# A change to a kernel

A Trainium2 kernel in raw Bass. Each change is traced through the code before it is run; then its result is given, and at the end why.

## The inputs

From the reference program:

~~~python
kernel_name = 'mk_seq_postln_d2_jaxref_r4_7f2bab'
~~~

The reference program's inputs, by name, type and shape:

~~~text
L0_attn_x: float32 [4, 1024, 256]
L0_attn_w_qkv: float32 [768, 256]
L0_attn_w_out: float32 [256, 256]
L0_ffn_W_r: float32 [256, 256]
L0_ffn_W_k: float32 [256, 256]
L0_ffn_W_v: float32 [256, 256]
L0_ffn_mu_r: float32 [256]
L0_ffn_mu_k: float32 [256]
L1_attn_Wq: float32 [256, 256]
L1_attn_bq: float32 [256]
L1_attn_Wk: float32 [256, 256]
L1_attn_bk: float32 [256]
L1_attn_Wv: float32 [256, 256]
L1_attn_bv: float32 [256]
L1_attn_Wo: float32 [256, 256]
L1_attn_bo: float32 [256]
L1_attn_random_features: float32 [16, 64]
L1_ffn_ln1_g: float32 [256]
L1_ffn_ln1_b: float32 [256]
L1_ffn_Wqkv: float32 [256, 768]
L1_ffn_Wproj: float32 [256, 256]
L1_ffn_ln2_g: float32 [256]
L1_ffn_ln2_b: float32 [256]
L1_ffn_Wgate: float32 [256, 8]
L1_ffn_W1: float32 [8, 256, 1024]
L1_ffn_b1: float32 [8, 1024]
L1_ffn_W2: float32 [8, 1024, 256]
L1_ffn_b2: float32 [8, 256]
~~~

## The kernel

This version passes the check below. Parts that the changes do not touch are left out, as marked.

~~~python
from collections import namedtuple
from contextlib import ExitStack
import numpy as np
import concourse.bass as bass
from concourse import mybir
ALU = mybir.AluOpType
ACT = mybir.ActivationFunctionType
AX = mybir.AxisListType
F32 = mybir.dt.float32
BF16 = mybir.dt.bfloat16
U32 = mybir.dt.uint32
P = 128
B, T, D = 4, 1024, 256
NT = T // P
NC = D // P
H, HD = 16, 16
HG = 4
NG = H // HG
WINDOW = 64
HALF = HD // 2
SCALE = HD ** -0.5
SLOTS = 6
KS = SLOTS * HD
KM = KS + 3
WQ = P + WINDOW
E_, F_, TOPK = 8, 1024, 2
N = B * T
CAP = 2 * N // E_
NF = F_ // P
CT = CAP // P
NEG = -2.0 ** 100
EPS = 1e-5
BANK = 512
FILLING = 2
DROPPED = 65536.0
def named(things):
    return namedtuple("Named", list(things))(*things.values())
def semaphores(nc, ctx, prefix, names):
    made = {n: ctx.enter_context(nc.semaphore(f"{prefix}_{n}")) for n in names.split()}
    return named(dict(made, all=[h for n, h in made.items() if not n.endswith("_gathered")]))
def clear(nc, sems):
    with nc.Block() as block:
        @block.gpsimd
        def _(pool):
            for s in sems.all:
                pool.sem_clear(s)
def dve_chain(dve, sem):
    count = [0]
    def link(ins):
        count[0] += 1
        ins.then_inc(sem, 1)
        dve.wait_ge(sem, count[0])
    return link
START_WINDOWED = ((-1.0, -0.5), (-0.85, -0.4), (-0.5, 0.0), 0.0)
START_CAUSAL = ((-1.0, -0.6), (-0.85, -0.2), (-0.5, 0.0), 0.0)
class Script:
    RING = 4
# ... lines 58 to 88 left out
        first = START_WINDOWED if windowed else START_CAUSAL
# ... lines 90 to 99 left out
        self.order, self.bank, self.after = {}, {}, {}
# ... lines 101 to 114 left out
        self.first = {}
# ... lines 116 to 125 left out
    def heads_in_bank(x, w):
        return u.psum[:, plan.bank[x], 0:2 * WQ].rearrange("p (h w) -> p h w", h=2)[:, :, 0:w]
    def turned(x):
        return u.tr_spare if plan.spare[x] else u.tr
# ... lines 130 to 137 left out
        def _(sp):
            for g in range(NG):
                sp.wait_ge(s.tr_read, order[("rows", g)] + 1)
                for j in range(3):
                    sp.dma_start(u.qk[g % 3][KS + j:KS + j + 1, 0:HG, :].rearrange("o h (t q) -> o (h t) q", q=P),
                                 u.mrow[32 * j:32 * j + 32, :]).then_inc(s.m_rows, 16)
            sp.wait_ge(s.m_rows, 48 * NG)
# ... lines 145 to 245 left out
        def _(act):
            for h in range(2):
                for c in range(NC):
                    act.wait_ge(s.xt_ready, 2 * h + c + 1)
                    if windowed:
                        act.activation(u.xt[:, c, BANK * h:BANK * h + BANK], u.psum[:, 2 * c + h, :], ACT.Copy
                                       ).then_inc(s.xt_read, 1)
                    else:
                        act.activation(u.xt[:, c, BANK * h:BANK * h + BANK], u.psum[:, 2 * c + h, :], ACT.Identity,
                                       scale=u.ln1g[:, c:c + 1], bias=u.ln1b[:, c:c + 1]).then_inc(s.xt_read, 1)
            for x in plan.steps:
                kind, g = x[:2]
                n = order.get(x)
                if kind == "exp":
                    t, (heads, a, e) = x[2:]
                    act.wait_ge(s.exp_ready, n + 1)
                    if plan.first[x[:3]] == x and NT * g + t >= 2:
                        back = divmod(NT * g + t - 2, NT)
                        act.wait_ge(s.pv_done, plan.last_values[back] + 1)
                    if windowed:
                        w = min(WQ, T - P * t)
                        act.activation(u.probs[t % 2][:, heads[0]:heads[0] + 2, 0:w], heads_in_bank(x, w),
                                       ACT.Exp, scale=SCALE).then_inc(s.exp_done, 1)
                    else:
                        act.activation(u.probs[t % 2][:, heads[0], a:e], u.psum[:, plan.bank[x], 0:e - a],
                                       ACT.Exp, scale=SCALE).then_inc(s.exp_done, 1)
                elif kind in ("high", "mid") and g < FILLING:
                    act.wait_ge(s.cut, order[x] + 1)
                    for d, y in repeats(4 * g + x[2])[kind == "mid"]:
                        ins = act.activation(d, y, ACT.Copy)
                    if kind == "mid":
                        ins.then_inc(s.repeated, 1)
                elif kind == "turn":
                    t = x[2]
                    act.wait_ge(s.tr_ready, n + 1)
                    act.activation(u.qk[g % 3][0:KS, :, P * t:P * t + P], turned(x)[0:KS, :, :], ACT.Copy
                                   ).then_inc(s.tr_read, 1)
                elif kind == "rows":
                    act.wait_ge(s.tr_ready, n + 1)
                    if g:
                        act.wait_ge(s.m_rows, 48 * g)
                    act.activation(u.mrow[0:KS, :], u.tr[0:KS, 0, :], ACT.Copy).then_inc(s.tr_read, 1)
                elif kind == "collect":
                    act.wait_ge(s.pv_done, plan.last_values[(g, NT - 1)] + 1)
                    if g:
                        act.wait_ge(s.out_ready, 2 * g)
                    act.activation(u.ot_sb[:, :], u.ot[:, :], ACT.Copy).then_inc(s.o_read, 1)
# ... lines 293 to 385 left out
        def _(pool):
            for i in range(4 * FILLING, 4 * NG):
                pool.wait_ge(s.cut, order[("high", i // 4, i % 4)] + 1)
                for d, x in repeats(i)[0]:
                    pool.tensor_copy(d, x)
                pool.wait_ge(s.cut, order[("mid", i // 4, i % 4)] + 1)
                for d, x in repeats(i)[1]:
                    ins = pool.tensor_copy(d, x)
                ins.then_inc(s.repeated, 1)
    clear(nc, s)
ATT_SEMS = ("xt_ready xt_read pj_ready pj_read cut repeated tr_ready tr_read "
            "max_ready max_read m_parts m_rows exp_ready exp_done pv_done o_read out_ready out_read chain")
def constants():
# ... lines 399 to 401 left out
    def by_tile(x):
        return np.tile(x.reshape(NT, P, HD).transpose(1, 0, 2), HG).astype(np.float32)
# ... lines 404 to 419 left out
def sbuf(nc, ctx, made, name, shape, dtype=F32):
    made[name] = ctx.enter_context(nc.sbuf_tensor(f"b_{name}", shape, dtype))
# ... lines 422 to 446 left out
    psum = u["psum"]
# ... lines 448 to 451 left out
def norm_stats(dve, y, u, tiles):
    for t in tiles:
        ins = dve.bn_stats(u.bn[:, t, :], y[:, t, :])
    return ins
def norm_variance(dve, link, u, s):
    for t in range(NT):
        ins = dve.bn_aggr(u.mv[:, t, :], u.bn[:, t, :])
    link(ins)
    dve.tensor_scalar(u.var[:, :], u.mv[:, :, 1], EPS, None, ALU.add).then_inc(s.var_ready, 1)
def norm_root(act, u, s, k):
    act.wait_ge(s.var_ready, k + 1)
    act.activation(u.lnv[:, :], u.var[:, :], ACT.Ln).then_inc(s.ln_done, 1)
    act.wait_ge(s.ln_done, k + 1)
    act.activation(u.root[:, :], u.lnv[:, :], ACT.Exp, scale=-0.5).then_inc(s.root_ready, 1)
def norm_apply(dve, link, y, out, u, s, k, half_ready=None):
    dve.wait_ge(s.root_ready, k + 1)
    link(dve.tensor_tensor(u.nt[:, :], u.root[:, :], u.root[:, :], ALU.mult))
    link(dve.tensor_tensor(u.nt[:, :], u.nt[:, :], u.var[:, :], ALU.mult))
    link(dve.tensor_scalar(u.nt[:, :], u.nt[:, :], -0.5, 1.5, ALU.mult, ALU.add))
    link(dve.tensor_tensor(u.rstd[:, :], u.root[:, :], u.nt[:, :], ALU.mult))
    for t in range(NT):
        ins = dve.tensor_scalar(out[:, t, :], y[:, t, :], u.mv[:, t, 0:1], u.rstd[:, t:t + 1],
                                ALU.subtract, ALU.mult)
        if half_ready is not None and t % 4 == 3:
            ins.then_inc(half_ready, 1)
    return ins
NORM_SEMS = " var_ready ln_done root_ready chain "
def turn_tiles(pe, src, u, s, half_ready=None, taken=0):
    for h in range(2):
        if half_ready is not None:
            pe.wait_ge(half_ready, h + 1)
        if h == 0 and taken:
            pe.wait_ge(s.taken, taken)
        for c in range(NC):
            for t in range(4):
                ins = pe.transpose(u.psum[:, 2 * c + h, P * t:P * t + P], src[:, 4 * h + t, P * c:P * c + P], u.id32[:, :])
            ins.then_inc(s.turned, 1)
def take_turned(act, dst, u, s, k, gain=None, offset=None):
    for h in range(2):
        for c in range(NC):
            act.wait_ge(s.turned, 4 * k + 2 * h + c + 1)
            d = dst[:, c, BANK * h:BANK * h + BANK]
            if gain is None:
                act.activation(d, u.psum[:, 2 * c + h, :], ACT.Copy).then_inc(s.taken, 1)
            else:
                act.activation(d, u.psum[:, 2 * c + h, :], ACT.Identity, scale=gain[:, c:c + 1],
                               bias=offset[:, c:c + 1]).then_inc(s.taken, 1)
def pair_product(pe, bank, lhs, rhs, k):
    for t in range(2):
# ... lines 501 to 504 left out
def bank_pair(u, bank):
    return u.psum[:, bank, :].rearrange("p (t d) -> p t d", t=2)
def pair(x, k):
    return x[:, 2 * k:2 * k + 2, :].rearrange("p t d -> p (t d)")
POST0_SEMS = ("turned taken pj_ready y_done x1_ready mix_r mix_k r_ready r_low r_exp r_plus k_ready k_low k_done "
              "v_ready v_done sum_done") + NORM_SEMS
def scatter_slots(pool, u, slots_dram, gathered):
    for k in range(TOPK):
        for t in range(NT):
            pool.indirect_dma_start(
                out=slots_dram, out_offset=bass.IndirectOffsetOnAxis(ap=u.write_at[:, k, t:t + 1], axis=0),
                in_=u.token[:, t:t + 1], in_offset=None, bounds_check=E_ * CAP - 1, oob_is_err=False
            ).then_inc(gathered, 16)
def mixing(nc, u, s, slots_dram, slots_gathered):
    with nc.Block() as block:
        @block.gpsimd
        def _(pool):
            scatter_slots(pool, u, slots_dram, slots_gathered)
        @block.tensor
        def _(pe):
            turn_tiles(pe, u.o, u, s)
            for k in range(4):
                if k % 2 == 0:
                    pe.wait_ge(s.taken, k + 2)
                if k >= 2:
                    pe.wait_ge(s.y_done, k - 1)
                pair_product(pe, u.psum[:, 4 + k % 2, :], u.xt, u.wout, k).then_inc(s.pj_ready, 1)
            turn_tiles(pe, u.src, u, s, half_ready=s.x1_ready)
            for k in range(4):
                if k % 2 == 0:
                    pe.wait_ge(s.mix_r, k + 2)
                if k >= 2:
                    pe.wait_ge(s.r_low, k - 1)
                pair_product(pe, u.psum[:, 4 + k % 2, :], u.xr, u.wr, k).then_inc(s.r_ready, 1)
            for h in range(2):
                pe.wait_ge(s.mix_k, 2 * h + 2)
                for c in range(NC):
                    for a in range(NC):
                        ins = pe.matmul(u.psum[:, 2 * c + h, :], u.wk0[:, a, P * c:P * c + P],
                                        u.xk[:, a, BANK * h:BANK * h + BANK], start=(a == 0), stop=(a == NC - 1))
                    ins.then_inc(s.k_ready, 1)
            for k in range(4):
                if k % 2 == 0:
                    pe.wait_ge(s.k_done, k + 2)
                if k >= 2:
                    pe.wait_ge(s.v_done, k - 1)
                pair_product(pe, u.psum[:, 6 + k % 2, :], u.xt, u.wv0, k).then_inc(s.v_ready, 1)
        @block.scalar
        def _(act):
            take_turned(act, u.xt, u, s, 0)
            norm_root(act, u, s, 0)
            take_turned(act, u.x1t[:, :, 1:T + 1], u, s, 1)
            for k in range(4):
                act.wait_ge(s.r_low, k + 1)
                act.activation(pair(u.r, k), pair(u.r, k), ACT.Exp, scale=-1.0).then_inc(s.r_exp, 1)
                act.wait_ge(s.r_exp, k + 1)
                act.activation(pair(u.r, k), pair(u.r, k), ACT.Identity, bias=u.one[:, :]).then_inc(s.r_plus, 1)
            for h in range(2):
                for c in range(NC):
                    act.wait_ge(s.k_ready, 2 * h + c + 1)
                    act.activation(pair(u.y, 2 * c + h), u.psum[:, 2 * c + h, :], ACT.Relu).then_inc(s.k_low, 1)
            norm_root(act, u, s, 1)
        @block.vector
        def _(dve):
            link = dve_chain(dve, s.chain)
            dve.memset(u.x1t[:, :, 0:1], 0.0)
            for k in range(4):
                dve.wait_ge(s.pj_ready, k + 1)
                dve.tensor_tensor(pair(u.y, k), u.psum[:, 4 + k % 2, :], pair(u.src, k), ALU.add).then_inc(s.y_done, 1)
                dve.wait_ge(s.y_done, k + 1)
                ins = norm_stats(dve, u.y, u, (2 * k, 2 * k + 1))
            link(ins)
            norm_variance(dve, link, u, s)
            norm_apply(dve, link, u.y, u.src, u, s, 0, half_ready=s.x1_ready)
            def low(k):
                dve.wait_ge(s.r_ready, k + 1)
                dve.tensor_scalar(pair(u.r, k), u.psum[:, 4 + k % 2, :], -87.0, None, ALU.max).then_inc(s.r_low, 1)
            def mix(h, out, mu, done):
                span = slice(BANK * h, BANK * h + BANK)
                for c in range(NC):
                    dve.scalar_tensor_tensor(out[:, c, span], u.dx[:, c, span], mu[:, c:c + 1], u.x1t[:, c, span],
                                             ALU.mult, ALU.add).then_inc(done, 1)
            for h in range(2):
                dve.wait_ge(s.taken, 4 + 2 * h + 2)
                link(dve.tensor_tensor(u.dx[:, :, BANK * h:BANK * h + BANK], u.x1t[:, :, BANK * h + 1:BANK * h + BANK + 1],
                                       u.x1t[:, :, BANK * h:BANK * h + BANK], ALU.subtract))
                mix(h, u.xr, u.mur, s.mix_r)
            low(0)
            mix(0, u.xk, u.muk, s.mix_k)
            low(1)
            mix(1, u.xk, u.muk, s.mix_k)
            low(2)
            low(3)
            for k in range(4):
                dve.wait_ge(s.r_plus, k + 1)
                link(dve.reciprocal(pair(u.r, k), pair(u.r, k)))
                h, c = divmod(k, NC)
                dve.wait_ge(s.k_low, k + 1)
                dve.wait_ge(s.mix_k, 4)
                dve.tensor_tensor(u.xt[:, c, BANK * h:BANK * h + BANK], pair(u.y, 2 * c + h), u.psum[:, 2 * c + h, :],
                                  ALU.mult).then_inc(s.k_done, 1)
            dve.wait_ge(s.k_done, 4)
            for k in range(4):
                dve.wait_ge(s.v_ready, k + 1)
                dve.tensor_tensor(pair(u.r, k), u.psum[:, 6 + k % 2, :], pair(u.r, k), ALU.mult).then_inc(s.v_done, 1)
                dve.wait_ge(s.v_done, k + 1)
                dve.tensor_tensor(pair(u.y, k), pair(u.r, k), pair(u.src, k), ALU.add).then_inc(s.sum_done, 1)
                dve.wait_ge(s.sum_done, k + 1)
                ins = norm_stats(dve, u.y, u, (2 * k, 2 * k + 1))
            link(ins)
            norm_variance(dve, link, u, s)
            link(norm_apply(dve, link, u.y, u.src, u, s, 1))
    clear(nc, s)
LIN_SEMS = ("turned taken q_ready q_min q_exp q_done k_ready k_add k_min k_exp k_done v_ready v_done kv_ready kvm_done "
            "m_ready m_done a_ready a_done out_ready y_done res_ready") + NORM_SEMS
def linear_attention(nc, u, s):
    with nc.Block() as block:
        @block.tensor
        def _(pe):
            turn_tiles(pe, u.src, u, s)
            pe.wait_ge(s.taken, 4)
            for c in range(NC):
                for h in range(2):
                    for a in range(NC):
                        ins = pe.matmul(u.psum[:, 2 * c + h, :], u.wq1[:, a, P * c:P * c + P],
                                        u.xt[:, a, BANK * h:BANK * h + BANK], start=(a == 0), stop=(a == NC - 1))
                    ins.then_inc(s.q_ready, 1)
            for k in range(4):
                if k >= 2:
                    pe.wait_ge(s.k_add, k - 1)
                    pe.wait_ge(s.v_done, k - 1)
                pair_product(pe, u.psum[:, 4 + k % 2, :], u.xt, u.wk1, k).then_inc(s.k_ready, 1)
                pair_product(pe, u.psum[:, 6 + k % 2, :], u.xt, u.wv1, k).then_inc(s.v_ready, 1)
            pe.wait_ge(s.k_done, 4)
            pe.wait_ge(s.v_done, 4)
            for c in range(NC):
                for t in range(NT):
                    ins = pe.matmul(u.psum[:, 4, P * c:P * c + P], u.o[:, t, P * c:P * c + P], u.y[:, t, P * c:P * c + P],
                                    start=(t == 0), stop=(t == NT - 1))
            ins.then_inc(s.kv_ready, 1)
            pe.wait_ge(s.kvm_done, 1)
            for c in range(NC):
                ins = pe.matmul(u.psum[:, 5, P * c:P * c + P], u.kvm[:, c, :], u.bg[:, :], start=True, stop=True)
            ins.then_inc(s.m_ready, 1)
            pe.wait_ge(s.m_done, 1)
            for c in range(NC):
                ins = pe.matmul(u.psum[:, 6, D * c:D * c + D], u.mt[:, c, :], u.wo1[:, c, :], start=True, stop=True)
            ins.then_inc(s.a_ready, 1)
            pe.wait_ge(s.a_done, 1)
            pe.wait_ge(s.q_done, 4)
            for k in range(4):
                pair_product(pe, u.psum[:, k, :], u.phq, u.am, k).then_inc(s.out_ready, 1)
        @block.scalar
        def _(act):
            take_turned(act, u.xt, u, s, 0)
            for j in range(4):
                act.wait_ge(s.q_min, j + 1)
                d = (slice(None), j // 2, slice(BANK * (j % 2), BANK * (j % 2) + BANK))
                act.activation(u.qexp[d], u.qexp[d], ACT.Exp).then_inc(s.q_exp, 1)
            for k in range(4):
                act.wait_ge(s.k_min, k + 1)
                act.activation(pair(u.o, k), pair(u.o, k), ACT.Exp).then_inc(s.k_exp, 1)
            act.wait_ge(s.m_ready, 1)
            act.activation(u.mt[:, :, :].rearrange("p c x -> p (c x)"), u.psum[:, 5, 0:D], ACT.Copy).then_inc(s.m_done, 1)
            act.wait_ge(s.a_ready, 1)
            act.activation(u.am[:, :, :].rearrange("p c x -> p (c x)"), u.psum[:, 6, :], ACT.Copy).then_inc(s.a_done, 1)
            norm_root(act, u, s, 0)
            norm_root(act, u, s, 1)
        @block.gpsimd
        def _(pool):
            pool.wait_ge(s.turned, 4)
            pool.tensor_tensor(u.src[:, :, :], u.src[:, :, :], u.bo[:, :].unsqueeze(1).broadcast_to([P, NT, D]),
                               ALU.add).then_inc(s.res_ready, 1)
        @block.vector
        def _(dve):
            link = dve_chain(dve, s.chain)
            def span(j):
                return (slice(None), j // 2, slice(BANK * (j % 2), BANK * (j % 2) + BANK))
            for j in range(4):
                dve.wait_ge(s.q_ready, j + 1)
                dve.tensor_scalar(u.qexp[span(j)], u.psum[:, j, :], u.bq[:, j // 2:j // 2 + 1], 0.0, ALU.add, ALU.min
                                  ).then_inc(s.q_min, 1)
            for k in range(4):
                dve.wait_ge(s.k_ready, k + 1)
                dve.tensor_tensor(u.kx[:, 2 * k:2 * k + 2, :], bank_pair(u, 4 + k % 2),
                                  u.bk[:, :].unsqueeze(1).broadcast_to([P, 2, D]), ALU.add).then_inc(s.k_add, 1)
                dve.wait_ge(s.k_add, k + 1)
                dve.tensor_scalar(pair(u.o, k), pair(u.kx, k), 0.0, None, ALU.min).then_inc(s.k_min, 1)
                dve.wait_ge(s.v_ready, k + 1)
                dve.tensor_tensor(u.y[:, 2 * k:2 * k + 2, :], bank_pair(u, 6 + k % 2),
                                  u.bv[:, :].unsqueeze(1).broadcast_to([P, 2, D]), ALU.add).then_inc(s.v_done, 1)
                dve.wait_ge(s.q_exp, k + 1)
                dve.scalar_tensor_tensor(u.phq[span(k)], u.psum[:, k, :], u.bq_plus[:, k // 2:k // 2 + 1],
                                         u.qexp[span(k)], ALU.add, ALU.max).then_inc(s.q_done, 1)
            for k in range(4):
                dve.wait_ge(s.k_exp, k + 1)
                dve.scalar_tensor_tensor(pair(u.o, k), pair(u.kx, k), 1.0, pair(u.o, k), ALU.add, ALU.max
                                         ).then_inc(s.k_done, 1)
            dve.wait_ge(s.kv_ready, 1)
            dve.tensor_tensor(u.kvm[:, :, :], u.psum[:, 4, 0:D].rearrange("p (c x) -> p c x", c=NC),
                              u.blocks[:, :].unsqueeze(1).broadcast_to([P, NC, P]), ALU.mult).then_inc(s.kvm_done, 1)
            dve.wait_ge(s.res_ready, 1)
            dve.wait_ge(s.kv_ready, 1)
            for k in range(4):
                dve.wait_ge(s.out_ready, k + 1)
                dve.tensor_tensor(pair(u.y, k), u.psum[:, k, :], pair(u.src, k), ALU.add).then_inc(s.y_done, 1)
                dve.wait_ge(s.y_done, k + 1)
                ins = norm_stats(dve, u.y, u, (2 * k, 2 * k + 1))
            link(ins)
            norm_variance(dve, link, u, s)
            link(norm_apply(dve, link, u.y, u.x3, u, s, 0))
            link(norm_stats(dve, u.x3, u, range(NT)))
            norm_variance(dve, link, u, s)
            link(norm_apply(dve, link, u.x3, u.src, u, s, 1))
    clear(nc, s)
ROUTE_SEMS = ("turned taken pj_ready y_done x4_ready z_ready z_out lg_ready shifted exp_done mask_ready pos_ready "
              "src_in slots_gathered") + NORM_SEMS
def route(nc, b, u, s, x_dram, z_dram, x4_dram):
    with nc.Block() as block:
        @block.sync
        def _(sp):
            sp.dma_start(u.src[:, :, :], x_dram[bass.ds((b + 1) % B, 1), :, :].rearrange("o (t p) d -> p (o t) d", p=P)
                         ).then_inc(s.src_in, 16)
            sp.wait_ge(s.z_ready, 2)
            sp.dma_start(z_dram[bass.ds(b * T, T), :].rearrange("(t p) d -> p t d", p=P), u.z[:, :, :]
                         ).then_inc(s.z_out, 16)
            sp.wait_ge(s.x4_ready, 1)
            sp.dma_start(x4_dram[bass.ds(b * T, T), :].rearrange("(t p) d -> p t d", p=P), u.x3[:, :, :]
                         ).then_inc(s.z_out, 16)
            sp.wait_ge(s.z_out, 32)
            sp.wait_ge(s.src_in, 16)
        @block.tensor
        def _(pe):
            turn_tiles(pe, u.o, u, s)
            for k in range(4):
                if k % 2 == 0:
                    pe.wait_ge(s.taken, k + 2)
                if k >= 2:
                    pe.wait_ge(s.y_done, k - 1)
                pair_product(pe, u.psum[:, 4 + k % 2, :], u.xt, u.wproj, k).then_inc(s.pj_ready, 1)
            turn_tiles(pe, u.z, u, s, half_ready=s.z_ready)
            for t in range(NT):
                if t % 4 == 0:
                    pe.wait_ge(s.taken, 4 + t // 2 + 2)
                for c in range(NC):
                    ins = pe.matmul(u.psum[:, 6, E_ * t:E_ * t + E_], u.xt[:, c, P * t:P * t + P], u.wgate[:, c, :],
                                    start=(c == 0), stop=(c == NC - 1))
            ins.then_inc(s.lg_ready, 1)
            pe.wait_ge(s.mask_ready, 1)
            for t in range(NT):
                out = u.psum[:, 7, E_ * t:E_ * t + E_]
                pe.matmul(out, u.upto[:, :], u.chosen[:, t, :], start=True, stop=False)
                for a in range(t):
                    pe.matmul(out, u.ones16[:, :], u.chosen[:, a, :], start=False, stop=False)
                ins = pe.matmul(out, u.ones16[:, :], u.before[:, :], start=False, stop=True)
            ins.then_inc(s.pos_ready, 1)
        @block.scalar
        def _(act):
            take_turned(act, u.xt, u, s, 0)
            norm_root(act, u, s, 0)
            take_turned(act, u.xt, u, s, 1, u.ln2g, u.ln2b)
            act.wait_ge(s.shifted, 1)
            act.activation(u.gexp[:, :, :], u.gexp[:, :, :], ACT.Exp).then_inc(s.exp_done, 1)
        @block.vector
        def _(dve):
            link = dve_chain(dve, s.chain)
            for k in range(4):
                dve.wait_ge(s.pj_ready, k + 1)
                dve.tensor_tensor(pair(u.y, k), u.psum[:, 4 + k % 2, :], pair(u.x3, k), ALU.add).then_inc(s.y_done, 1)
                dve.wait_ge(s.y_done, k + 1)
                ins = norm_stats(dve, u.y, u, (2 * k, 2 * k + 1))
            link(ins)
            norm_variance(dve, link, u, s)
            norm_apply(dve, link, u.y, u.z, u, s, 0, half_ready=s.z_ready)
            dve.wait_ge(s.slots_gathered, 16 * TOPK * NT * (b + 1))
            link(dve.tensor_copy(u.token[:, :], u.next_token[:, :]))
            dve.tensor_scalar(u.next_token[:, :], u.next_token[:, :], float(T), None, ALU.add)
# ... lines 782 to 823 left out
            link(dve.tensor_tensor(u.before[:, :], u.before[:, :], u.count[:, :], ALU.add))
        @block.gpsimd
        def _(pool):
            pool.wait_ge(s.y_done, 4)
            pool.tensor_tensor(u.x3[:, :, :], u.y[:, :, :], u.x3[:, :, :], ALU.add).then_inc(s.x4_ready, 1)
    clear(nc, s)
MOE_SEMS = ("sliced w0_in w1_in x0_gathered x1_gathered b2_in turned taken h_ready h_done y_ready y_done y0_out y1_out")
def load_expert(eng, e, j, u, w1_dram, w2_dram, sem):
    eng.dma_start(u.w1[j][:, :, :], w1_dram[bass.ds(e, 1), :, :].rearrange("o (c p) f -> p (o c) f", p=P)).then_inc(sem, 16)
    eng.dma_start(u.w2[j][:, :, :], w2_dram[bass.ds(e, 1), :, :].rearrange("o (n p) d -> p (o n) d", p=P)).then_inc(sem, 16)
def experts(nc, i, u, s, z_dram, w1_dram, w2_dram, b2_dram, y_dram):
    with nc.Block() as block:
        @block.sync
        def _(sp):
            load_expert(sp, 2 * i + 1, 1, u, w1_dram, w2_dram, s.w1_in)
            for j in range(2):
                sp.dma_start(u.b2b[j][:, :], b2_dram[bass.ds(2 * i + j, 1), :].partition_broadcast(P)
                             .rearrange("p o d -> p (o d)")).then_inc(s.b2_in, 16)
            for q in range(CT):
                if q == CT // 2:
                    sp.wait_ge(s.y_ready, CT // 2)
                    load_expert(sp, (2 * i + 2) % E_, 0, u, w1_dram, w2_dram, s.w0_in)
                sp.wait_ge(s.y_done, q + 1)
                sp.dma_start(y_dram[bass.ds(2 * CAP * i + 2 * P * q, 2 * P), :].rearrange("(t p) d -> p t d", p=P),
                             u.ye[q % 2][:, :, :]).then_inc((s.y0_out, s.y1_out)[q % 2], 16)
            sp.wait_ge(s.w0_in, 32)
            for q in range(2):
                sp.wait_ge((s.y0_out, s.y1_out)[q], 16 * CT // 2)
        @block.gpsimd
        def _(pool):
            pool.wait_ge(s.sliced, 1)
            for j in range(2):
                for t in range(CT):
                    pool.indirect_dma_start(
                        out=u.xg[j][:, t, :], out_offset=None, in_=z_dram,
                        in_offset=bass.IndirectOffsetOnAxis(ap=u.ids[:, j * CT + t:j * CT + t + 1], axis=0),
                        bounds_check=N - 1, oob_is_err=True).then_inc((s.x0_gathered, s.x1_gathered)[j], 16)
        @block.tensor
        def _(pe):
            def turn(j):
                if j:
                    pe.wait_ge(s.h_done, 16 * j)
                pe.wait_ge((s.x0_gathered, s.x1_gathered)[j], 16 * CT * (i + 1))
                for c in range(NC):
                    for h in range(2):
                        for t in range(4):
                            ins = pe.transpose(u.psum[:, 2 * c + h, P * t:P * t + P],
                                               u.xg[j][:, 4 * h + t, P * c:P * c + P], u.id32[:, :])
                        ins.then_inc(s.turned, 1)
            for j in range(2):
                turn(j)
                pe.wait_ge(s.taken, 4 * (j + 1))
                if j:
                    pe.wait_ge(s.w1_in, 32)
                for n in range(NF):
                    for h in range(2):
                        k = 2 * n + h
                        if k >= 4:
                            pe.wait_ge(s.h_done, 16 * j + k - 3)
                        for c in range(NC):
                            ins = pe.matmul(u.psum[:, k % 4, :], u.w1[j][:, c, P * n:P * n + P],
                                            u.xgt[:, c, BANK * h:BANK * h + BANK], start=(c == 0), stop=(c == NC - 1))
                        ins.then_inc(s.h_ready, 1)
                pe.wait_ge(s.h_done, 16 * (j + 1))
                for k in range(CT // 2):
                    q = CT // 2 * j + k
                    if q >= 4:
                        pe.wait_ge(s.y_done, q - 3)
                    for t in range(2):
                        for n in range(NF):
                            ins = pe.matmul(u.psum[:, 4 + k, D * t:D * t + D],
                                            u.hid[:, n, P * (2 * k + t):P * (2 * k + t + 1)], u.w2[j][:, n, :],
                                            start=(n == 0), stop=(n == NF - 1))
                    ins.then_inc(s.y_ready, 1)
        @block.scalar
        def _(act):
            for j in range(2):
                for c in range(NC):
                    for h in range(2):
                        act.wait_ge(s.turned, 4 * j + 2 * c + h + 1)
                        act.activation(u.xgt[:, c, BANK * h:BANK * h + BANK], u.psum[:, 2 * c + h, :], ACT.Identity,
                                       scale=u.ln2g[:, c:c + 1], bias=u.ln2b[:, c:c + 1]).then_inc(s.taken, 1)
                if j:
                    act.wait_ge(s.y_ready, 4 * j)
                for n in range(NF):
                    for h in range(2):
                        k = 2 * n + h
                        act.wait_ge(s.h_ready, 16 * j + k + 1)
                        act.activation(u.hid[:, n, BANK * h:BANK * h + BANK], u.psum[:, k % 4, :], ACT.Gelu,
                                       bias=u.b1s[:, j * NF + n:j * NF + n + 1]).then_inc(s.h_done, 1)
        @block.vector
        def _(dve):
            dve.tensor_copy(u.ids[:, :], u.slots[:, bass.ds(2 * CT * i, 2 * CT)])
            dve.tensor_copy(u.b1s[:, :], u.b1[:, bass.ds(2 * NF * i, 2 * NF)]).then_inc(s.sliced, 1)
            dve.wait_ge(s.b2_in, 32)
            for q in range(CT):
                j, k = divmod(q, CT // 2)
                dve.wait_ge(s.y_ready, q + 1)
                if q >= 2:
                    dve.wait_ge((s.y0_out, s.y1_out)[q % 2], 16 * (q // 2))
                dve.tensor_tensor(u.ye[q % 2][:, :, :], u.psum[:, 4 + k, :].rearrange("p (t d) -> p t d", t=2),
                                  u.b2b[j][:, :].unsqueeze(1).broadcast_to([P, 2, D]), ALU.add).then_inc(s.y_done, 1)
    clear(nc, s)
COMBINE_SEMS = "sliced x4_in r0_gathered r1_gathered r2_gathered r3_gathered r4_gathered r5_gathered r6_gathered r7_gathered sum_done out_ready out_done" + NORM_SEMS
def combine(nc, b, u, s, x4_dram, y_dram, out_dram):
    gathered = (s.r0_gathered, s.r1_gathered, s.r2_gathered, s.r3_gathered, s.r4_gathered, s.r5_gathered,
                s.r6_gathered, s.r7_gathered)
    with nc.Block() as block:
        @block.gpsimd
        def _(pool):
            pool.wait_ge(s.sliced, 1)
            for t in range(NT):
                for k in range(TOPK):
                    pool.indirect_dma_start(
                        out=u.rows[:, TOPK * t + k, :], out_offset=None, in_=y_dram,
                        in_offset=bass.IndirectOffsetOnAxis(ap=u.at[:, k, t:t + 1], axis=0),
                        bounds_check=E_ * CAP - 1, oob_is_err=True).then_inc(gathered[t], 16)
        @block.scalar
        def _(act):
            norm_root(act, u, s, 0)
        @block.vector
        def _(dve):
            link = dve_chain(dve, s.chain)
            dve.tensor_copy(u.at[:, :, :], u.read_at[:, :, bass.ds(b * NT, NT)]).then_inc(s.sliced, 1)
            link(dve.tensor_copy(u.gate[:, :, :], u.gates[:, :, bass.ds(b * NT, NT)]))
            dve.wait_ge(s.x4_in, 16)
            for t in range(NT):
                dve.wait_ge(gathered[t], 16 * TOPK * (b + 1))
                for k in range(TOPK):
                    dve.scalar_tensor_tensor(u.y[:, t, :], u.rows[:, TOPK * t + k, :], u.gate[:, k, t:t + 1],
                                             u.y[:, t, :], ALU.mult, ALU.add).then_inc(s.sum_done, 1)
                    dve.wait_ge(s.sum_done, TOPK * t + k + 1)
                ins = norm_stats(dve, u.y, u, (t,))
            link(ins)
            norm_variance(dve, link, u, s)
            norm_apply(dve, link, u.y, u.y, u, s, 0).then_inc(s.out_ready, 1)
        @block.sync
        def _(sp):
            sp.dma_start(u.y[:, :, :], x4_dram[bass.ds(b * T, T), :].rearrange("(t p) d -> p t d", p=P)
                         ).then_inc(s.x4_in, 16)
            sp.wait_ge(s.out_ready, 1)
            sp.dma_start(out_dram[bass.ds(b, 1), :, :].rearrange("o (t p) d -> p (o t) d", p=P), u.y[:, :, :]
                         ).then_inc(s.out_done, 16)
            sp.wait_ge(s.out_done, 16)
    clear(nc, s)
def lasting_buffers(nc, ctx, u):
    for name, shape, dtype in (
            ("y", [P, NT, D], F32), ("id32", [P, P], F32),
            ("gates", [P, TOPK, B * NT], F32), ("read_at", [P, TOPK, B * NT], U32), ("gate", [P, TOPK, NT], F32),
            ("bn", [P, NT, 6], F32), ("mv", [P, NT, 2], F32), ("var", [P, NT], F32), ("lnv", [P, NT], F32),
            ("root", [P, NT], F32), ("nt", [P, NT], F32), ("rstd", [P, NT], F32),
            ("ln2g", [P, NC], F32), ("ln2b", [P, NC], F32)):
        sbuf(nc, ctx, u, name, shape, dtype)
    u["psum"] = ctx.enter_context(nc.psum_tensor("b_psum", [P, 8, BANK], F32))
# ... lines 978 to 1003 left out
    def part(i, j):
        return u["probs"][i][:, 2 * j:2 * j + 2, :]
    def tiles(x):
        return x.rearrange("p a (t d) -> p (a t) d", d=D)
# ... lines 1008 to 1014 left out
def set_up(nc, ctx, made, a, slots_dram):
    u = named(made)
    loaded = ctx.enter_context(nc.semaphore("weights_in"))
    zeroed = ctx.enter_context(nc.semaphore("zeroed"))
    fixed = ctx.enter_context(nc.semaphore("fixed"))
    gram = ctx.enter_context(nc.semaphore("gram_ready"))
# ... lines 1021 to 1026 left out
    with nc.Block() as block:
        @block.sync
        def _(sp):
            sp.dma_start(u.src[:, :, :], a["x"][0:1, :, :].rearrange("o (t p) d -> p (o t) d", p=P)).then_inc(loaded, 16)
            for n in names:
                sp.dma_start(made[n][:], a[n]).then_inc(loaded, 16)
            sp.dma_start(tables, a["tables"]).then_inc(loaded, 16)
            for n in ("bk", "bv", "bo"):
                sp.dma_start(made[n][:, :], a[n].partition_broadcast(P).rearrange("p o d -> p (o d)")).then_inc(loaded, 16)
            for j in range(P // HD):
                sp.dma_start(u.rft[:, HD * j:HD * j + HD], a["rft"]).then_inc(loaded, 16)
            sp.wait_ge(zeroed, 1)
            sp.dma_start(slots_dram.rearrange("(r p) o -> r (p o)", p=P), u.no_token[:, :]).then_inc(loaded, 16)
            sp.wait_ge(loaded, 16 * (count + 1))
        @block.vector
        def _(dve):
            dve.memset(u.no_token[:, :], 0).then_inc(zeroed, 1)
            for i in range(3):
                dve.memset(u.v[i][:, :, :, HD:32], 1.0)
                dve.memset(u.qk[i][KS:KS + 32, HG:2 * HG, :], 1.0)
            dve.memset(u.before[:, :], 0.0)
            dve.memset(u.one[:, :], 1.0)
            dve.memset(u.ones16[:, :], 1.0)
            dve.wait_ge(loaded, 16 * (count + 1))
            for i, t in enumerate(bf16_tables):
                part = tables[:, sum(width[:i]):sum(width[:i + 1])]
                dve.tensor_copy(t, part if width[i] == P else part.rearrange("p (h w) -> p h w", h=2))
            dve.tensor_copy(u.token[:, :], u.next_token[:, :])
            for k in range(TOPK):
                dve.tensor_scalar(u.write_at[:, k, :], u.next_token[:, :], float(T * k), None, ALU.add)
            dve.tensor_scalar(u.bq_plus[:, :], u.bq[:, :], 1.0, None, ALU.add).then_inc(fixed, 1)
            dve.wait_ge(gram, 1)
            dve.tensor_tensor(u.bg[:, :], u.psum[:, 0, 0:P], u.blocks[:, :], ALU.mult).then_inc(fixed, 1)
        @block.tensor
        def _(pe):
            pe.wait_ge(loaded, 16 * (count + 1))
            pe.matmul(u.psum[:, 0, 0:P], u.rft[:, :], u.rft[:, :], start=True, stop=True).then_inc(gram, 1)
def table_of_slots(nc, ctx, u, slots_dram):
    s = semaphores(nc, ctx, "table", "read floats turned taken")
    with nc.Block() as block:
        @block.sync
        def _(sp):
            sp.dma_start(u.slot_rows[:, :], slots_dram.rearrange("(r p) o -> r (p o)", p=P)).then_inc(s.read, 16)
        @block.vector
        def _(dve):
            dve.wait_ge(s.read, 16)
            dve.tensor_copy(u.slot_floats[:, :], u.slot_rows[:, :]).then_inc(s.floats, 1)
            dve.wait_ge(s.turned, 1)
            dve.tensor_copy(u.slots[:, :], u.psum[:, 0, 0:E_ * CT]).then_inc(s.taken, 1)
        @block.tensor
        def _(pe):
            pe.wait_ge(s.floats, 1)
            pe.transpose(u.psum[:, 0, 0:E_ * CT], u.slot_floats[:, :], u.id32[0:E_ * CT, 0:E_ * CT]).then_inc(s.turned, 1)
def two_layers(nc, a, out):
    slots_dram = nc.dram_tensor("slots", (E_ * CAP, 1), U32, kind="Internal").ap()
    z_dram = nc.dram_tensor("normed", (N, D), F32, kind="Internal").ap()
    x4_dram = nc.dram_tensor("before_last_norm", (N, D), F32, kind="Internal").ap()
    y_dram = nc.dram_tensor("expert_rows", (E_ * CAP, D), F32, kind="Internal").ap()
    with ExitStack() as ctx:
# ... lines 1086 to 1090 left out
        rt = semaphores(nc, ctx, "route", ROUTE_SEMS)
        moe = semaphores(nc, ctx, "moe", MOE_SEMS)
        comb = semaphores(nc, ctx, "comb", COMBINE_SEMS)
        nc.scalar.preload_act_table_set("natural_log_exp_and_others")
        with ExitStack() as layer:
# ... lines 1096 to 1106 left out
            with nc.Block() as block:
                @block.gpsimd
                def _(pool):
                    scatter_slots(pool, u, slots_dram, rt.slots_gathered)
                    pool.wait_ge(rt.slots_gathered, 16 * TOPK * NT * (B + 1))
        with ExitStack() as layer:
            made = dict(lasting)
# ... lines 1114 to 1123 left out
            sbuf(nc, layer, made, "slot_rows", [E_ * CT, P], U32)
            sbuf(nc, layer, made, "slot_floats", [E_ * CT, P])
            sbuf(nc, layer, made, "slots", [P, E_ * CT], U32)
            sbuf(nc, layer, made, "ids", [P, 2 * CT], U32)
            sbuf(nc, layer, made, "b1", [P, E_ * NF])
            sbuf(nc, layer, made, "b1s", [P, 2 * NF])
            sbuf(nc, layer, made, "rows", [P, TOPK * NT, D])
            sbuf(nc, layer, made, "at", [P, TOPK, NT], U32)
            u = named(made)
            first = layer.enter_context(nc.semaphore("first_expert_in"))
            table_of_slots(nc, ctx, u, slots_dram)
            with nc.Block() as block:
                @block.sync
                def _(sp):
                    sp.dma_start(u.b1[:, :], a["b1"]).then_inc(first, 16)
                    load_expert(sp, 0, 0, u, a["W1"], a["W2"], first)
                    sp.wait_ge(first, 48)
            with nc.Fori(0, E_ // 2) as i:
                experts(nc, i, u, moe, z_dram, a["W1"], a["W2"], a["b2"], y_dram)
            with nc.Fori(0, B) as b:
                combine(nc, b, u, comb, x4_dram, y_dram, out)
def kernel(**inputs):
    import concourse.bacc as bacc
    from concourse.bass_utils import run_bass_kernel_spmd as run
    x = {k: np.asarray(v) for k, v in inputs.items()}
    def rows(w):
        return np.ascontiguousarray(w.reshape(NC, P, -1).transpose(1, 0, 2))
    def cols(v):
# ... lines 1152 to 1173 left out
    for name, v in arrays.items():
        sent["in_" + name] = np.ascontiguousarray(v)
        a[name] = nc.dram_tensor("in_" + name, v.shape, mybir.dt.from_np(v.dtype), kind="ExternalInput").ap()
    out = nc.dram_tensor("out", (B, T, D), F32, kind="ExternalOutput").ap()
# ... lines 1178 to 1180 left out
~~~

## The check

Each version is built for the chip and then run in the instruction-level simulator with its race detector on. The run must end, and the outputs must be finite and agree with the reference within bounds. A version can fail by a data race, a semaphore race, a deadlock, NaN or inf, wrong values, a read of memory that it has not written, or a refusal by the build. The simulator fills memory that was never written with NaN and refuses most reads of bytes that still belong to an earlier tile. The race detector takes semaphore waits and drains, with what follows from them, as order. Queue order serves between TensorE's matmuls and transposes, except in the row-tile case below; on another engine it does not order a compute instruction's write after an earlier compute instruction's read, whatever the distance. It also counts as data races, when nothing orders them, two engines on one PSUM bank and 32-partition quadrant, reads included; two matmuls from different row tiles of one tiling mode into one bank and quadrant; and two Pool instructions in which different Q7 cores both read or both write the same 16 partitions, the cores being counted from each operand's start partition. A wait on an engine's compute instruction covers its earlier compute instructions. Most reads of SBUF or PSUM bytes last written under another tensor's name are refused, padding included.

## Change 1, to the kernel above

~~~diff
--- before.py
+++ after.py
@@ -831,6 +831,35 @@
 def load_expert(eng, e, j, u, w1_dram, w2_dram, sem):
     eng.dma_start(u.w1[j][:, :, :], w1_dram[bass.ds(e, 1), :, :].rearrange("o (c p) f -> p (o c) f", p=P)).then_inc(sem, 16)
     eng.dma_start(u.w2[j][:, :, :], w2_dram[bass.ds(e, 1), :, :].rearrange("o (n p) d -> p (o n) d", p=P)).then_inc(sem, 16)
+def gather_tokens(pool, j, u, z_dram, sem):
+    for t in range(CT):
+        pool.indirect_dma_start(
+            out=u.xg[j][:, t, :], out_offset=None, in_=z_dram,
+            in_offset=bass.IndirectOffsetOnAxis(ap=u.ids[:, j * CT + t:j * CT + t + 1], axis=0),
+            bounds_check=N - 1, oob_is_err=True).then_inc(sem, 16)
+def first_expert(nc, u, s, first, b1_dram, w1_dram, w2_dram, z_dram):
+    with nc.Block() as block:
+        @block.sync
+        def _(sp):
+            sp.dma_start(u.b1[:, :], b1_dram).then_inc(first, 16)
+            load_expert(sp, 0, 0, u, w1_dram, w2_dram, first)
+            sp.wait_ge(first, 48)
+        @block.vector
+        def _(dve):
+            dve.tensor_copy(u.ids[:, :], u.slots[:, 0:2 * CT]).then_inc(s.sliced, 1)
+        @block.gpsimd
+        def _(pool):
+            pool.wait_ge(s.sliced, 1)
+            gather_tokens(pool, 0, u, z_dram, s.x0_gathered)
+            gather_tokens(pool, 1, u, z_dram, s.x1_gathered)
+        @block.tensor
+        def _(pe):
+            pe.wait_ge(s.x0_gathered, 16 * CT)
+            turn_tiles(pe, u.xg[0], u, s)
+        @block.scalar
+        def _(act):
+            take_turned(act, u.xgt, u, s, 0, u.ln2g, u.ln2b)
+    clear(nc, s)
 def experts(nc, i, u, s, z_dram, w1_dram, w2_dram, b2_dram, y_dram):
     with nc.Block() as block:
         @block.sync
@@ -852,28 +881,14 @@
         @block.gpsimd
         def _(pool):
             pool.wait_ge(s.sliced, 1)
-            for j in range(2):
-                for t in range(CT):
-                    pool.indirect_dma_start(
-                        out=u.xg[j][:, t, :], out_offset=None, in_=z_dram,
-                        in_offset=bass.IndirectOffsetOnAxis(ap=u.ids[:, j * CT + t:j * CT + t + 1], axis=0),
-                        bounds_check=N - 1, oob_is_err=True).then_inc((s.x0_gathered, s.x1_gathered)[j], 16)
+            gather_tokens(pool, 0, u, z_dram, s.x0_gathered)
+            pool.wait_ge(s.turned, 4)
+            gather_tokens(pool, 1, u, z_dram, s.x1_gathered)
         @block.tensor
         def _(pe):
-            def turn(j):
+            for j in range(2):
                 if j:
-                    pe.wait_ge(s.h_done, 16 * j)
-                pe.wait_ge((s.x0_gathered, s.x1_gathered)[j], 16 * CT * (i + 1))
-                for c in range(NC):
-                    for h in range(2):
-                        for t in range(4):
-                            ins = pe.transpose(u.psum[:, 2 * c + h, P * t:P * t + P],
-                                               u.xg[j][:, 4 * h + t, P * c:P * c + P], u.id32[:, :])
-                        ins.then_inc(s.turned, 1)
-            for j in range(2):
-                turn(j)
-                pe.wait_ge(s.taken, 4 * (j + 1))
-                if j:
+                    pe.wait_ge(s.taken, 4)
                     pe.wait_ge(s.w1_in, 32)
                 for n in range(NF):
                     for h in range(2):
@@ -887,6 +902,9 @@
                 pe.wait_ge(s.h_done, 16 * (j + 1))
                 for k in range(CT // 2):
                     q = CT // 2 * j + k
+                    if k == 1:
+                        pe.wait_ge(s.x0_gathered if j else s.x1_gathered, 16 * CT * (i + 1 + j))
+                        turn_tiles(pe, u.xg[1 - j], u, s)
                     if q >= 4:
                         pe.wait_ge(s.y_done, q - 3)
                     for t in range(2):
@@ -898,22 +916,20 @@
         @block.scalar
         def _(act):
             for j in range(2):
-                for c in range(NC):
-                    for h in range(2):
-                        act.wait_ge(s.turned, 4 * j + 2 * c + h + 1)
-                        act.activation(u.xgt[:, c, BANK * h:BANK * h + BANK], u.psum[:, 2 * c + h, :], ACT.Identity,
-                                       scale=u.ln2g[:, c:c + 1], bias=u.ln2b[:, c:c + 1]).then_inc(s.taken, 1)
                 if j:
-                    act.wait_ge(s.y_ready, 4 * j)
+                    act.wait_ge(s.y_ready, 4)
                 for n in range(NF):
                     for h in range(2):
                         k = 2 * n + h
                         act.wait_ge(s.h_ready, 16 * j + k + 1)
                         act.activation(u.hid[:, n, BANK * h:BANK * h + BANK], u.psum[:, k % 4, :], ACT.Gelu,
                                        bias=u.b1s[:, j * NF + n:j * NF + n + 1]).then_inc(s.h_done, 1)
+                take_turned(act, u.xgt, u, s, j, u.ln2g, u.ln2b)
         @block.vector
         def _(dve):
-            dve.tensor_copy(u.ids[:, :], u.slots[:, bass.ds(2 * CT * i, 2 * CT)])
+            dve.wait_ge(s.x0_gathered, 16 * CT * (i + 1))
+            dve.wait_ge(s.x1_gathered, 16 * CT * (i + 1))
+            dve.tensor_copy(u.ids[:, :], u.slots[:, bass.ds(2 * CT * ((i + 1) % (E_ // 2)), 2 * CT)])
             dve.tensor_copy(u.b1s[:, :], u.b1[:, bass.ds(2 * NF * i, 2 * NF)]).then_inc(s.sliced, 1)
             dve.wait_ge(s.b2_in, 32)
             for q in range(CT):
@@ -924,47 +940,55 @@
                 dve.tensor_tensor(u.ye[q % 2][:, :, :], u.psum[:, 4 + k, :].rearrange("p (t d) -> p t d", t=2),
                                   u.b2b[j][:, :].unsqueeze(1).broadcast_to([P, 2, D]), ALU.add).then_inc(s.y_done, 1)
     clear(nc, s)
-COMBINE_SEMS = "sliced x4_in r0_gathered r1_gathered r2_gathered r3_gathered r4_gathered r5_gathered r6_gathered r7_gathered sum_done out_ready out_done" + NORM_SEMS
-def combine(nc, b, u, s, x4_dram, y_dram, out_dram):
-    gathered = (s.r0_gathered, s.r1_gathered, s.r2_gathered, s.r3_gathered, s.r4_gathered, s.r5_gathered,
-                s.r6_gathered, s.r7_gathered)
+COMBINE_SEMS = "sliced x4_in sum_done out_ready out_done " + " ".join(f"r{n}_gathered" for n in range(2 * NT)) + NORM_SEMS
+def combine(nc, i, u, s, x4_dram, y_dram, out_dram):
+    gathered = [h for n, h in s._asdict().items() if n.endswith("_gathered")]
     with nc.Block() as block:
         @block.gpsimd
         def _(pool):
             pool.wait_ge(s.sliced, 1)
-            for t in range(NT):
-                for k in range(TOPK):
-                    pool.indirect_dma_start(
-                        out=u.rows[:, TOPK * t + k, :], out_offset=None, in_=y_dram,
-                        in_offset=bass.IndirectOffsetOnAxis(ap=u.at[:, k, t:t + 1], axis=0),
-                        bounds_check=E_ * CAP - 1, oob_is_err=True).then_inc(gathered[t], 16)
+            for j in range(2):
+                for t in range(NT):
+                    for k in range(TOPK):
+                        pool.indirect_dma_start(
+                            out=u.rows[j][:, TOPK * t + k, :], out_offset=None, in_=y_dram,
+                            in_offset=bass.IndirectOffsetOnAxis(ap=u.at[:, k, NT * j + t:NT * j + t + 1], axis=0),
+                            bounds_check=E_ * CAP - 1, oob_is_err=True).then_inc(gathered[NT * j + t], 16)
         @block.scalar
         def _(act):
             norm_root(act, u, s, 0)
+            norm_root(act, u, s, 1)
         @block.vector
         def _(dve):
             link = dve_chain(dve, s.chain)
-            dve.tensor_copy(u.at[:, :, :], u.read_at[:, :, bass.ds(b * NT, NT)]).then_inc(s.sliced, 1)
-            link(dve.tensor_copy(u.gate[:, :, :], u.gates[:, :, bass.ds(b * NT, NT)]))
-            dve.wait_ge(s.x4_in, 16)
-            for t in range(NT):
-                dve.wait_ge(gathered[t], 16 * TOPK * (b + 1))
-                for k in range(TOPK):
-                    dve.scalar_tensor_tensor(u.y[:, t, :], u.rows[:, TOPK * t + k, :], u.gate[:, k, t:t + 1],
-                                             u.y[:, t, :], ALU.mult, ALU.add).then_inc(s.sum_done, 1)
-                    dve.wait_ge(s.sum_done, TOPK * t + k + 1)
-                ins = norm_stats(dve, u.y, u, (t,))
-            link(ins)
-            norm_variance(dve, link, u, s)
-            norm_apply(dve, link, u.y, u.y, u, s, 0).then_inc(s.out_ready, 1)
+            dve.tensor_copy(u.at[:, :, :], u.read_at[:, :, bass.ds(2 * i * NT, 2 * NT)]).then_inc(s.sliced, 1)
+            link(dve.tensor_copy(u.gate_pair[:, :, :], u.gates[:, :, bass.ds(2 * i * NT, 2 * NT)]))
+            dve.wait_ge(s.x4_in, 32)
+            for j in range(2):
+                y = u.sums[j]
+                for t in range(NT):
+                    dve.wait_ge(gathered[NT * j + t], 16 * TOPK * (i + 1))
+                    for k in range(TOPK):
+                        dve.scalar_tensor_tensor(y[:, t, :], u.rows[j][:, TOPK * t + k, :],
+                                                 u.gate_pair[:, k, NT * j + t:NT * j + t + 1],
+                                                 y[:, t, :], ALU.mult, ALU.add).then_inc(s.sum_done, 1)
+                        dve.wait_ge(s.sum_done, TOPK * (NT * j + t) + k + 1)
+                    ins = norm_stats(dve, y, u, (t,))
+                link(ins)
+                norm_variance(dve, link, u, s)
+                norm_apply(dve, link, y, y, u, s, j, half_ready=s.out_ready)
         @block.sync
         def _(sp):
-            sp.dma_start(u.y[:, :, :], x4_dram[bass.ds(b * T, T), :].rearrange("(t p) d -> p t d", p=P)
-                         ).then_inc(s.x4_in, 16)
-            sp.wait_ge(s.out_ready, 1)
-            sp.dma_start(out_dram[bass.ds(b, 1), :, :].rearrange("o (t p) d -> p (o t) d", p=P), u.y[:, :, :]
-                         ).then_inc(s.out_done, 16)
-            sp.wait_ge(s.out_done, 16)
+            for j in range(2):
+                sp.dma_start(u.sums[j][:, :, :], x4_dram[bass.ds((2 * i + j) * T, T), :].rearrange("(t p) d -> p t d", p=P)
+                             ).then_inc(s.x4_in, 16)
+            for j in range(2):
+                for h in range(2):
+                    sp.wait_ge(s.out_ready, 2 * j + h + 1)
+                    sp.dma_start(out_dram[bass.ds(2 * i + j, 1), BANK * h:BANK * h + BANK, :]
+                                 .rearrange("o (t p) d -> p (o t) d", p=P), u.sums[j][:, 4 * h:4 * h + 4, :]
+                                 ).then_inc(s.out_done, 16)
+            sp.wait_ge(s.out_done, 64)
     clear(nc, s)
 def lasting_buffers(nc, ctx, u):
     for name, shape, dtype in (
@@ -1127,21 +1151,18 @@
             sbuf(nc, layer, made, "ids", [P, 2 * CT], U32)
             sbuf(nc, layer, made, "b1", [P, E_ * NF])
             sbuf(nc, layer, made, "b1s", [P, 2 * NF])
-            sbuf(nc, layer, made, "rows", [P, TOPK * NT, D])
-            sbuf(nc, layer, made, "at", [P, TOPK, NT], U32)
+            sbuf(nc, layer, made, "at", [P, TOPK, 2 * NT], U32)
+            sbuf(nc, layer, made, "gate_pair", [P, TOPK, 2 * NT])
+            made["rows"] = [layer.enter_context(nc.sbuf_tensor(f"b_rows{i}", [P, TOPK * NT, D], F32)) for i in range(2)]
+            made["sums"] = [made["y"], layer.enter_context(nc.sbuf_tensor("b_sums1", [P, NT, D], F32))]
             u = named(made)
             first = layer.enter_context(nc.semaphore("first_expert_in"))
             table_of_slots(nc, ctx, u, slots_dram)
-            with nc.Block() as block:
-                @block.sync
-                def _(sp):
-                    sp.dma_start(u.b1[:, :], a["b1"]).then_inc(first, 16)
-                    load_expert(sp, 0, 0, u, a["W1"], a["W2"], first)
-                    sp.wait_ge(first, 48)
+            first_expert(nc, u, moe, first, a["b1"], a["W1"], a["W2"], z_dram)
             with nc.Fori(0, E_ // 2) as i:
                 experts(nc, i, u, moe, z_dram, a["W1"], a["W2"], a["b2"], y_dram)
-            with nc.Fori(0, B) as b:
-                combine(nc, b, u, comb, x4_dram, y_dram, out)
+            with nc.Fori(0, B // 2) as i:
+                combine(nc, i, u, comb, x4_dram, y_dram, out)
 def kernel(**inputs):
     import concourse.bacc as bacc
     from concourse.bass_utils import run_bass_kernel_spmd as run
~~~

### Trace

1. The diff, hunk by hunk.
   - New `gather_tokens` issues CT = 4 or 8 indirect DMAs into `u.xg[j]`. N = 4096, CAP = 2·4096/8 = 1024, so CT = 8.
   - New `first_expert` loads b1 and expert 0, copies `ids` for pair 0, gathers both `xg`, turns `xg[0]` into banks 0-3, evacuates it to `xgt`, then clears.
   - `experts`, Pool: gathers for the next pair, the second one behind `turned >= 4`.
   - `experts`, PE: the turn moves to k == 1 of the second product. ACT: `take_turned` moves to the end of each j. DVE: waits on both gathers before rewriting `ids`.
   - `combine`: two batches per trip, 16 gather semaphores, `rows[2]`, `sums[2]`, `gate_pair`, four output DMAs.
   - `two_layers`: buffers, the call, and the loop bound.

2. Gather counts. `x0_gathered` and `x1_gathered` end in `_gathered`, so `clear` skips them. `first_expert` brings each to 128 (16·8). In `experts` trip i, DVE waits for 128(i+1) on both: met by the previous block's gathers. Pool then adds 128 each, giving 128(i+2). PE at j = 0, k = 1 waits `x1_gathered >= 128(i+1)`, at j = 1 `x0_gathered >= 128(i+2)`. These match `16 * CT * (i + 1 + j)`.

3. Does a wait for 128(i+1) on x1 admit increments of the new gather? Pool issues x1's new gather only after `turned >= 4`, which PE reaches only after passing its x1 wait. DVE waits both values before incrementing `sliced`, and Pool waits on `sliced`, so no new increment precedes DVE's wait. DVE's x0 wait likewise comes before `sliced`. PE's x0 wait at j = 1 needs the full new total. No mixture is possible.

4. Does Pool overwrite `xg[0]` while PE still reads it? The x0 gather of trip i starts after `sliced`. The last read of `xg[0]` was turn in `first_expert` or in trip i-1 at j = 1, k = 1. ACT waited every `turned` there, and the block end plus `clear` separate it. `xg[1]` is rewritten after `turned >= 4`, the four increments of the j = 0 turn reading it, which is the last increment of that turn. Closed.
   The counts of the gathers cross block boundaries: their semaphores are not cleared. `ids` is read by those DMAs; DVE rewrites it only after both complete.

5. `ids` values. `first_expert` copies columns 0:16 for pair 0, experts 0 and 1. Trip i copies pair i+1 mod 4; at i = 3 pair 0 again. `u.ids` width is 2·CT = 16. `u.b1s` uses pair i. In trip 0 it is fresh. The expert order j matches `xg[j]`: `xgt` at entry holds expert 2i, the j = 0 turn brings `xg[1]` = 2i+1, the j = 1 turn brings `xg[0]` of the next pair = 2i+2. Right.
   Who orders `b1s` before Gelu? DVE writes it and increments `sliced`; ACT's Gelu reads it.

6. Follow that. Before, the chain was: `sliced` by DVE, Pool waits, gathers, PE waits the gather, transposes, ACT waits `turned`, then Gelu. That chain ordered the write of `b1s` before ACT's read. After: ACT in trip i at j = 0 waits `h_ready >= k + 1`. PE raises `h_ready` after matmuls at j = 0, n = 0 that wait on nothing: the `if j:` waits are skipped, `k >= 4` is later. So PE starts at once, `h_ready` reaches 1, and ACT reads `u.b1s[:, 0:1]`. DVE writes `b1s` after two gather waits and a copy of `ids`. Nothing in ACT or PE waits for `sliced`; the only waiter is Pool's `pool.wait_ge(s.sliced, 1)`. Is there an indirect order through `h_done` or `y_done`? PE's first `y_done` wait is at q >= 4, after all j = 0 Gelus. PE's x1 wait at k == 1 concerns DMA increments of the previous trip. So the write of `b1s` in trip 0 and the ACT read of `b1s` in the same block are unordered.

7. Could the block boundary help? The write is inside the same block as the read, on another engine, so the barriers between blocks do not order them. In trip 0 `b1s` has never been written: `first_expert` writes `ids`, not `b1s`. If ACT arrived first it would read bytes not yet written as `b1s`. In time: DVE's waits on x0 and x1. In `first_expert`, only x0 is awaited by PE; the x1 gathers were issued right behind x0, 8 DMAs of 128 KiB, and the sync engine's weight load of about 2 MiB also fills that block. DVE then makes two small copies, the fixed cost about 60 cycles or more each. PE's first group is two fp32 matmuls of 512 columns, likely longer than the two copies. So the value read is plausibly written in time, but the order is absent either way, and the race detector reports missing order.

8. Other places in `experts`. PSUM banks 0-3 at the j = 0 turn: PE waited `h_done >= 16`, so ACT's reads are finished. After the turn, `k == 1` matmuls go to bank 5. ACT's `take_turned(…, j, …)` waits 4j + 1 to 4j + 4; `turn_tiles` issues h outer, c inner, as does `take_turned`. `xgt` is overwritten after all h matmuls of j: ACT waits `turned`, PE's queue completes earlier work in order. PE at j = 1 waits `taken >= 4`. The next trip reads `xgt` after ACT's work and the clear. `hid` at j = 1: ACT waits `y_ready >= 4`, and PE's k = 1..3 do not need ACT. No cycle. `y_ready` for DVE: q up to 7; the bank for q = 4 waits `y_done >= 1`. Sync waits `y_ready >= 4` before reloading w[0], whose readers ended.

9. Deadlock check on Pool: `turned >= 4` is reached at j = 0, x0 gathers proceed earlier. Good. In `first_expert`, `turn_tiles` has taken = 0 and half_ready None; `s.sliced`, `turned`, `taken` are cleared at its end. `z_dram` is whole since earlier blocks waited `z_out`. `ids` there is unread by others. `ln2g` is lasting.

10. `combine`. Gather semaphores reach 32 per trip; DVE waits 32(i+1), i = 0, 1. The filter picks exactly r0 to r15 in definition order, if the named tuple keeps it; `all` does not end in `_gathered`. `out_ready` gets two increments per j: 4 total; sync waits 1 to 4. `sum_done` peaks at 32. `norm_root` k = 1 waits `var_ready >= 2`. Its second `var` write follows reads in `norm_apply` j = 0 that were linked. `mv` and `rstd` are rewritten after same-engine reads in the last unlinked tensor_scalars: `bn_aggr` for j = 1 comes after DVE `sum_done` waits on later DVE instructions, which cover earlier ones. `rows` of trip 1 are written after trip 0's DVE reads, across the block. Space: `rows` grows by 16 KiB and `sums1` by 8 KiB per partition; the list of other buffers is partly left out, so no total is formed.
    Semaphore total grows by 8; the count made in left-out lines cannot be formed.

11. Weighing. The gather and PSUM pipelining holds. The removed chain from `sliced` through the gather and `turned` to ACT leaves `b1s` written by DVE and read by ACT's Gelu with no order, on every trip of `experts`. The missing order holds on every schedule; a read of the unwritten buffer needs ACT to arrive first, which is less likely than the detector's report. The forecast is a data race on `b1s`.

Verdict before the run: it fails with a data race (chance of passing: 6 in 100).

### Result

The version failed with a data race.

~~~text
RaceCondition: Single-core race (core 0)
READ(b_b1s) without proper synchronization with prior op WRITE(b_b1s) which is DVE instruction #3622, but this READ is only synchronized with DVE instructions through #3620.
Prior Instruction I-7684 : DVE TensorCopy out=[dt.float32@b_b1s_set:[[16, 128], [1, 16]]] in=[dt.float32@b_b1_set:R[DVE_tmp_7689][[64, 128], [1, 16]]]  update:S[moe_sliced]++1
Current Instruction I-7587 : ACT Activation wait:S[moe_h_ready]>=1 out=[dt.float32@b_hid_set:[[8192, 128], [1, 512]]] in=[dt.float32@b_psum_set:[[4096, 128], [1, 512]], dt.float32@b_b1s_set:[[16, 128], [1, 1]], 1, 0] func=ActivationFunctionType.Gelu  update:S[moe_h_done]++1
~~~

## Trying a fix

Step 6 found this fault. The prior write is DVE instruction #3622, the `b_b1s` copy that raises `moe_sliced`; the Gelu behind `moe_h_ready` >= 1 is synchronized with DVE only through #3620. A repair can make ACT wait for `s.sliced` before its first Gelu.

~~~diff
--- before.py
+++ after.py
@@ -916,4 +916,5 @@
         @block.scalar
         def _(act):
+            act.wait_ge(s.sliced, 1)
             for j in range(2):
                 if j:
~~~

The increment of `sliced` sits on the `b1s` copy itself, so one ACT wait orders that write before all 32 Gelus of the trip. DVE reaches it after gathers issued in the previous block, so no cycle forms. No count or buffer grows. The remaining risk is a second fault hidden behind this one: the last x1 gather, which no `wait_ge` awaits, or something in `combine`, whose chains read as ordered. Chance of passing: 85 in 100.

The patched version passed the check.

The pass confirms that order on `sliced` was the missing piece, and the check found no second fault behind it; the patched version was not run on a chip. It cures the fault but adds more order than needed. DVE raises `sliced` only after both gather waits and the copy of `ids`, so the first Gelus now wait behind these too. Moving the `b1s` copy, with its own semaphore, ahead of those waits would avoid that.

## Why change 1 failed

Before the change an indirect chain protected these lines: `sliced`, Pool's gathers, PE's gather wait and transposes, `turned`, then ACT. Change 1 moved the first turn into the previous block, and the chain left with it.

The rule is from the Trainium skill's big-picture page: engines run in parallel and synchronize only through semaphores. A chip could read unwritten biases in trip 0, or the previous pair's later. How often is not run.

The trace in hindsight. The forecast was right, and by the real cause; step 6 decided it. Step 7's judgement that the value is "plausibly written in time" rests on a timing guess that no run on a chip shows. Step 10 left the space and semaphore totals open because of left-out lines. The failing version reached the simulator, and the patched version, with the same buffers and semaphores, passed, so both fit. The check named nothing against the gather counts, the turns in banks 0-3 or the two-batch `combine`.

To carry over. When work is pipelined into the previous block and its waits leave with it, list every buffer those waits ordered indirectly. A small per-trip slice such as `b1s`, read by an engine that never waited on its writer directly, still needs some path of waits from the write to the read.
